# A change to a kernel

A Trainium2 kernel in raw Bass. Each change is traced through the code before it is run; then its result is given, and at the end why.

## The inputs

From the reference program:

~~~python
kernel_name = 'mk_flamingo_gated_d1_seqx_r4_c8a348'
~~~

The reference program's inputs, by name, type and shape:

~~~text
x: float32 [4, 512, 256]
ctx_1024: float32 [4, 512, 256]
g_xattn: float32 [1]
g_ffn: float32 [1]
L0_xattn_wq: float32 [1024, 256]
L0_xattn_wk: float32 [1024, 256]
L0_xattn_wv: float32 [1024, 256]
L0_xattn_wo: float32 [256, 1024]
L0_ffn_shared_up: float32 [2, 128, 256]
L0_ffn_shared_down: float32 [2, 256, 128]
L0_ffn_routed_up: float32 [16, 128, 256]
L0_ffn_routed_down: float32 [16, 256, 128]
L0_ffn_router_w: float32 [16, 256]
~~~

## The kernel

This version passes the check below. Parts that the changes do not touch are left out, as marked.

~~~python
from contextlib import ExitStack
import numpy as np
from concourse import mybir
F32 = mybir.dt.float32
F32R = mybir.dt.float32r
ALU = mybir.AluOpType
ACT = mybir.ActivationFunctionType
AX_X = mybir.AxisListType.X
P = 128
B, L, D = 4, 512, 256
H, DH, W = 16, 64, 64
QUAD = 32
ROPE_BASE = 10000.0
KC = D // P
TT = L // P
G = 4
GD = G * DH
GROUPS = H // G
UNITS = B * GROUPS
CHUNKS = UNITS * G
NS, NR, TOPK = 2, 16, 4
NE = NS + NR
SENT = 8 - TOPK
EPS = 1e-5
SCALE = float(DH) ** -0.5
MASKED = -1e30
PIECE = KC * D
WPIECES = 4 * GROUPS
RAW = 4
WARM_UP = 3
BUFS = 4
ORDER = [("k", 0), ("v", 0), ("q", 0), ("k", 1), ("q", 1), ("v", 1), ("q", 2), ("k", 2), ("v", 2), ("y", 0),
         ("q", 3), ("k", 3), ("v", 3), ("y", 1), ("y", 2), ("y", 3)]
PIECE_OF = {name: i for i, name in enumerate(ORDER)}
LO_ON_V = (0, 1, 2, 4, 6, 7, 8, 10, 12, 14, 16, 18, 20)
OPENED = 5
CLOSING = 61
WEIGHT_STEPS = {5: 9, 6: 10, 7: 11, 8: 12, 9: 13, 11: 14, 13: 15, 41: 16, 45: 17, 49: 18, 51: 19, 53: 20, 55: 21}
PRELOADED = 4
def products(stationary, moving):
    (sh, sl), (mh, ml) = stationary, moving
    return ((sh, mh), (sh, ml), (sl, mh))
def build(nc, x_d, ctx_d, gx_d, gf_d, w_d, e_d, rw_d, cos_d, sin_d, mask_d, ident_d, out_d):
    with ExitStack() as ctx:
        def sb(name, shape, dt=F32):
            return ctx.enter_context(nc.sbuf_tensor(name, shape, dt))
        def sem(name):
            return ctx.enter_context(nc.semaphore(name))
        x = sb("x", [P, B, TT, D])
        wh = sb("wh", [P, NE, PIECE], F32R)
        wl = sb("wl", [P, NE, PIECE], F32R)
        raw = sb("raw", [P, RAW, PIECE])
        xTh = [sb(f"xTh{i}", [P, KC, L], F32R) for i in range(2)]
        xTl = [sb(f"xTl{i}", [P, KC, L], F32R) for i in range(2)]
        craw = sb("craw", [P, KC, L])
        cos = sb("cos", [P, L])
        sin = sb("sin", [P, L])
        mask = sb("mask", [P, 2, P])
        ident = sb("ident", [P, P])
        xn = sb("xn", [P, TT, D])
        stats = sb("stats", [P, TT, 6])
# ... lines 62 to 104 left out
        gT_d = nc.dram_tensor("gate_scratch", (B, NR, L), F32).ap()
        ring = [ctx.enter_context(nc.psum_tensor(f"ring{i}", [P, 2, L], F32)) for i in range(2)]
        psS = [ctx.enter_context(nc.psum_tensor(f"psS{i}", [P, TT, P], F32)) for i in range(2)]
        psT = ctx.enter_context(nc.psum_tensor("psT", [P, TT, P], F32))
        psO = ctx.enter_context(nc.psum_tensor("psO", [P, L], F32))
        in_x = [sem(f"in_x{b}") for b in range(B)]
        in_x0 = [sem(f"in_x0_{half}") for half in range(2)]
        in_ctx = sem("in_ctx")
        in_ctx0 = [sem(f"in_ctx0_{kc}") for kc in range(KC)]
        in_raw = [sem(f"in_raw{i}") for i in range(RAW)]
        in_ident, in_rope = sem("in_ident"), sem("in_rope")
        in_const = sem("in_const")
        idle_set = sem("idle_set")
# ... lines 118 to 143 left out
        up_pe, f_gelu, f_mul = sem("up_pe"), sem("f_gelu"), sem("f_mul")
        f_hi, f_lo, down_pe = sem("f_hi"), sem("f_lo"), sem("down_pe")
        z_out, out_done = sem("z_out"), sem("out_done")
        def slot(i):
            return i if i < NE else i - NE
        def expert_piece(e):
            return WPIECES + e
# ... lines 151 to 180 left out
        transposed = {2 * p + 3: 2 * p for p in range(CHUNKS // 2)}
        experts = [(b, e) for b in range(B) for e in range(NE)]
        N = len(experts)
        after = {n: [] for n in range(N + 2)}
        for e in range(NS + PRELOADED, NE):
            after[e - PRELOADED].append(("w", expert_piece(e)))
        for b in range(B - 1):
            for e, kind in ((4, "stat"), (6, "norm_a"), (7, "norm_b"), (9, "xT"), (10, "r"), (11, "rexp"),
                            (12, "pick_a"), (13, "pick_b"), (15, "gT")):
                in_part = kind in ("stat", "norm_a", "norm_b", "xT")
                after[b * NE + e].append((kind, b + 1 + (B if in_part else 0)))
            after[b * NE + 15] += [("spread", 4 * (b + 1) + quarter) for quarter in range(4)]
        for b in range(B):
            after[b * NE + NE + 1].append(("z", b))
        in_ring = ("xT", "q", "k", "v", "y", "r", "gT")
        opening = [("k", 0), ("v", 0), ("q", 0), ("k", 1), ("q", 1), ("v", 1), ("q", 2)]
# ... lines 197 to 201 left out
        def banks(job):
            if job in ring_at:
                r = ring[ring_at[job] % 2]
                return [r[:, 0, :], r[:, 1, :]]
            if job == ("gT", 0):
                return [psS[0][:, :, :].rearrange("p t c -> p (t c)")]
            return [psT[:, :, :].rearrange("p t c -> p (t c)"),
                    psO[:, :]]
        def both_banks(job):
            return ring[ring_at[job] % 2]
        def rotated(kind, u, pair=1):
            if kind == "k":
                return 2 * u + pair + 1
            return pair + 1 if u == 0 else u + 2
        def joined(kind, u, pair=1):
            return 2 * u + pair + 1 if kind == "k" or u < 2 else u + 3
        def rotations(kind, u):
            if kind == "k" or u == 0:
                return [(rotated(kind, u, pair), slice(pair, pair + 1)) for pair in range(2)]
            return [(rotated(kind, u), slice(0, 2))]
        def released(job):
            kind, n = job
            return {"xT": (xT_lo, n + 1), "q": (qk_mul[0], rotated("q", n)), "k": (qk_mul[1], rotated("k", n)),
                    "v": (v_out, n + 1), "y": (y_out, n + 1),
                    "r": (r_sub, n + 1), "gT": (gT_out, n + 1)}[kind]
        def fillings(u):
            return u // 2 + 1
        def side(j):
            return 0 if j < B else (j - B) % 2
        def wait_w_lo(eng, i):
            on_v = sum(n <= i for n in LO_ON_V)
            if i in LO_ON_V:
                eng.wait_ge(w_lo_v, on_v)
            else:
                eng.wait_ge(w_lo_p, i + 1 - on_v)
        def wait_slot_free(eng, i):
            if i >= NE:
                kind, g = ORDER[slot(i)]
                eng.wait_ge(y_pe if kind == "y" else v_pe, (B - 1) * GROUPS + g + 1)
        def gated_parts(n):
            if n < NS:
                return xTh[1][:, n, :], xTl[1][:, n, :]
            return oTh[:, n % 2, :], oTl[:, n % 2, :]
        def sums(b, half):
            if b % 2:
                return ring[1][:, half, :]
            return psS[half][:, :, :].rearrange("p t c -> p (t c)")
        consts = 16 * 4
        block = ctx.enter_context(nc.Block())
        @block.sync
        def _(sp):
            def load_piece(i):
                if i >= RAW:
                    sp.wait_ge(w_hi, i - RAW + 1)
                    wait_w_lo(sp, i - RAW)
                src = w_d[i] if i < WPIECES else e_d[i - WPIECES]
                sp.dma_start(raw[:, i % RAW, :], src).then_inc(in_raw[i % RAW], 16)
            def load_ctx(b):
                sp.wait_ge(c_lo, b + 1)
                sp.dma_start(craw[:, :, :], ctx_d[b]).then_inc(in_ctx, 16)
            def shift_values(u):
                sp.wait_ge(v_out, u + 1)
                sp.dma_start(v_sh[W:P, u % 2, :, :], v_al[0:W, u % 2, :, :]).then_inc(v_in[u % 2], 16)
                sp.dma_start(v_sh[0:W, u % 2, 1:TT, :],
                             v_al[W:P, u % 2, 0:TT - 1, :]).then_inc(v_in[u % 2], 16)
            def spread_gates(n):
                b, quarter = divmod(n, 4)
                if quarter == 0:
                    sp.wait_ge(gT_out, b + 1)
                    sp.dma_start(gT_d[b], gT).then_inc(gT_dram, 16)
                    sp.wait_ge(gT_dram, 16 * (b + 1))
                for r in range(quarter * NR // 4, (quarter + 1) * NR // 4):
                    if b:
                        sp.wait_ge(f_mul, (b - 1) * NR + r + 1)
                    elif r == 0:
                        sp.wait_ge(qk_rot[0], joined("q", UNITS - 1))
                        sp.wait_ge(qk_rot[1], joined("k", UNITS - 1))
                    elif r == 4:
                        sp.wait_ge(s_pe, CHUNKS)
                        sp.wait_ge(s_exp, CHUNKS)
                    sp.dma_start(gate_bc[:, r, :],
                                 gT_d[b, r].partition_broadcast(P)).then_inc(gate_in[r], 16)
            load_piece(0)
            for kc in range(KC):
                sp.dma_start(craw[:, kc, :], ctx_d[0][:, kc, :]).then_inc(in_ctx0[kc], 16)
            for half in range(2):
                part = slice(2 * half, 2 * half + 2)
                sp.dma_start(x[:, 0, part, :], x_d[0][:, part, :]).then_inc(in_x0[half], 16)
            load_piece(1)
            sp.dma_start(ident[:, :], ident_d).then_inc(in_ident, 16)
            load_piece(2)
            sp.dma_start(cos[:, :], cos_d).then_inc(in_rope, 16)
            sp.dma_start(sin[:, :], sin_d).then_inc(in_rope, 16)
            load_piece(3)
            for dst, src in ((mask[:, :, :], mask_d), (rw[:, :, :], rw_d),
                             (gates_in[:, 0:1], gx_d.partition_broadcast(P)),
                             (gates_in[:, 1:2], gf_d.partition_broadcast(P))):
                sp.dma_start(dst, src).then_inc(in_const, 16)
            def store(b):
                for t in range(TT):
                    sp.wait_ge(z_out, TT * b + t + 1)
                    sp.dma_start(out_d[b][:, t, :], x[:, b, t, :]).then_inc(out_done, 16)
            def do(job):
                kind, n = job
                if kind == "w" and n + RAW < WPIECES + NE:
                    load_piece(n + RAW)
                elif kind == "q" and n % GROUPS == 0 and n // GROUPS + 1 < B:
                    b = n // GROUPS + 1
                    sp.dma_start(x[:, b, :, :], x_d[b]).then_inc(in_x[b], 16)
                    load_ctx(b)
                elif kind == "v":
                    shift_values(n)
                elif kind == "spread":
                    spread_gates(n)
                elif kind == "z":
                    store(n)
            for job in [("w", 0), ("w", 1), ("w", 2), ("w", 3), ("v", 0), ("w", 4), ("w", 5), ("w", 6),
                        ("q", 0), ("v", 1), ("w", 7), ("w", 8)]:
                do(job)
            for c, jobs in steps:
                for job in jobs:
                    do(job)
            for quarter in range(4):
                do(("spread", quarter))
            for n in range(2, N + 2):
                for job in after[n]:
                    do(job)
            sp.wait_ge(out_done, 16 * TT * B)
        @block.gpsimd
        def _(pool):
            links = [0]
            def link(ins):
                links[0] += 1
                ins.then_inc(pool_link, 1)
                pool.wait_ge(pool_link, links[0])
            pool.memset(idle[:, :], 0.0).then_inc(idle_set, 1)
            pool.memset(kT[:, :, :, 0:W], 0.0)
            pool.memset(v_sh[0:W, :, 0, :], 0.0)
            pool.memset(pr[:, :, NR:], -1.0)
            pool.memset(mhalf[:, :], -0.5).then_inc(pool_init, 1)
            pool.wait_ge(pool_init, 1)
            def rotate_q(n):
                part = swap[:, 0, :, :]
                pool.wait_ge(qk_swap[0], rotated("q", n))
                link(pool.tensor_tensor(part, part, sin[:, :].unsqueeze(1).to_broadcast(part.shape),
                                        ALU.mult))
                pool.wait_ge(qk_mul[0], rotated("q", n))
                pool.tensor_tensor(qT[:, n % 2, :, :], qT[:, n % 2, :, :], part,
                                   ALU.add).then_inc(qk_rot[0], 1)
            def rotate_pair(i, n, pair):
                part = swap[:, i, pair, :]
                dst = (qT, kT)[i][:, n % 2, pair, W * i:W * i + L]
                pool.wait_ge(qk_swap[i], rotated("qk"[i], n, pair))
                link(pool.tensor_tensor(part, part, sin[:, :], ALU.mult))
                pool.wait_ge(qk_mul[i], rotated("qk"[i], n, pair))
                pool.tensor_tensor(dst, dst, part, ALU.add).then_inc(qk_rot[i], 1)
            def divide(c):
                pool.wait_ge(s_inv, c + 1)
                pool.tensor_tensor(prob[:, c % BUFS, :, :], prob[:, c % BUFS, :, :],
                                   rinv[:, c % BUFS, :].unsqueeze(2).to_broadcast([P, TT, P]),
                                   ALU.mult).then_inc(s_norm, 1)
            def do(job):
                kind, n = job
                if kind == "w" and n not in LO_ON_V:
                    pool.wait_ge(w_hi, n + 1)
                    pool.tensor_tensor(wl[:, slot(n), :], raw[:, n % RAW, :],
                                       wh[:, slot(n), :].bitcast(F32),
                                       ALU.subtract).then_inc(w_lo_p, 1)
                elif kind == "ctx":
                    pool.wait_ge(c_hi, n + 2)
                    pool.tensor_tensor(xTl[1][:, :, :], craw[:, :, :], xTh[1][:, :, :].bitcast(F32),
                                       ALU.subtract).then_inc(c_lo, 1)
                elif kind == "stat":
                    pool.wait_ge(ln_stat, n + 1)
                    if n:
                        pool.wait_ge(ln_norm, n)
                    power = pool.tensor_tensor(rstd[:, :], vare[:, :], mhalf[:, :], ALU.pow)
                    if n == 0:
                        power.then_inc(ln_rstd, 1)
                        return
                    link(power)
                    pool.tensor_tensor(shift[:, :], nmean[:, :], rstd[:, :], ALU.mult).then_inc(ln_rstd, 1)
            do(("stat", 0))
            pool.wait_ge(ln_norm, 1)
            do(("w", 3))
            pool.wait_ge(in_rope, 32)
            rotate_pair(1, 0, 0)
            rotate_pair(1, 0, 1)
            rotate_pair(0, 0, 0)
            rotate_pair(0, 0, 1)
            do(("w", 5))
            divide(0)
            rotate_pair(1, 1, 0)
            divide(1)
            rotate_pair(0, 1, 0)
            rotate_pair(0, 1, 1)
            divide(2)
            rotate_pair(1, 1, 1)
            divide(3)
            for c, jobs in steps:
                u, k = divmod(c, G)
                if k == 1 and u + 1 < UNITS:
                    rotate_q(u + 1)
                if k == 2 and u + 1 < UNITS:
                    rotate_pair(1, u + 1, 0)
                divide(c - 1)
                if k == 2 and u + 1 < UNITS:
                    rotate_pair(1, u + 1, 1)
                for job in jobs:
                    do(job)
            for c in range(CLOSING - 1, CHUNKS):
                divide(c)
            for n in range(2, N + 2):
                for job in after[n]:
                    do(job)
        @block.scalar
        def _(act):
            def round_bank_pair(dst, job, ready, done):
                act.wait_ge(ready, job[1] + 1)
                two = banks(job)
                if job in ring_at:
                    act.activation(dst[:, :, :], both_banks(job)[:, :, :], ACT.Copy).then_inc(done, 1)
                else:
                    act.activation(dst[:, 0, :], two[0], ACT.Copy)
                    act.activation(dst[:, 1, :], two[1], ACT.Copy).then_inc(done, 1)
            def gelu(n):
                act.wait_ge(up_pe, n + 1)
                if n >= 2:
                    act.wait_ge(f_lo, n - 1)
                act.activation(act_g[:, n % 2, :], ring[0][:, n % 2, :],
                               ACT.Gelu).then_inc(f_gelu, 1)
            def round_gated(n):
                b, e = experts[n]
                if e < NS:
                    act.wait_ge(f_gelu, n + 1)
                else:
                    act.wait_ge(f_mul, b * NR + e - NS + 1)
                if n < NS:
                    act.wait_ge(v_pe, UNITS)
                elif n < NS + 2:
                    act.wait_ge(y_pe, UNITS)
                else:
                    act.wait_ge(down_pe, 2 * (n - 1))
                src = act_g if e < NS else act_f
                act.activation(gated_parts(n)[0], src[:, n % 2, :], ACT.Copy).then_inc(f_hi, 1)
            def expert(n):
                if 1 <= n <= N:
                    round_gated(n - 1)
                if n < N:
                    gelu(n)
            def do(job):
                kind, n = job
                if kind == "w":
                    act.wait_ge(in_raw[n % RAW], 16 * (n // RAW + 1))
                    wait_slot_free(act, n)
                    act.activation(wh[:, slot(n), :], raw[:, n % RAW, :], ACT.Copy).then_inc(w_hi, 1)
                elif kind == "ctx" and n == 0:
                    for kc in range(KC):
                        act.wait_ge(in_ctx0[kc], 16)
                        act.activation(xTh[1][:, kc, :], craw[:, kc, :], ACT.Copy).then_inc(c_hi, 1)
                elif kind == "ctx":
                    act.wait_ge(in_ctx, 16 * n)
                    act.wait_ge(v_pe, GROUPS * n)
                    act.activation(xTh[1][:, :, :], craw[:, :, :], ACT.Copy).then_inc(c_hi, 1)
                elif kind == "xT":
                    round_bank_pair(xTh[side(n)], job, xT_pe, xT_hi)
                elif kind == "v":
                    act.wait_ge(v_pe, n + 1)
                    if n >= 2:
                        act.wait_ge(oT_pe, 2 * (n - 1))
                        act.wait_ge(v_in[n % 2], 32 * (fillings(n) - 1))
                    act.activation(v_al[:, n % 2, :, :].rearrange("p t d -> p (t d)"),
                                   both_banks(job)[:, :, :].rearrange("p a n -> p (a n)"),
                                   ACT.Copy).then_inc(v_out, 1)
                elif kind == "expert":
                    expert(n)
                elif kind == "rexp":
                    act.wait_ge(r_sub, n + 1)
                    act.activation(lexp[:, :, :], lex[:, :, :], ACT.Exp).then_inc(r_exp, 1)
                elif kind in ("norm_a", "norm_b"):
                    normalise(n, kind)
            def normalise(j, kind):
                act.wait_ge(ln_rstd, j + 1)
                act.wait_ge(xT_pe, j)
                for t in range(TT // 2) if kind == "norm_a" else range(TT // 2, TT):
                    last = act.activation(xn[:, t, :], x[:, j % B, t, :], ACT.Identity,
                                          bias=shift[:, t:t + 1], scale=rstd[:, t:t + 1])
                if kind == "norm_b":
                    last.then_inc(ln_norm, 1)
            def softmax_numerator(c):
                act.wait_ge(s_max, c + 1)
                if c >= BUFS:
                    act.wait_ge(p_pe, c - BUFS + 1)
                for t in range(TT):
                    last = act.activation(prob[:, c % BUFS, t, :], sneg[c % BUFS][:, t, :], ACT.Exp,
                                          bias=nmax[:, c % 4, t:t + 1], scale=-1.0,
                                          accum_out=rsum[:, c % 4, t:t + 1])
                last.then_inc(s_exp, 1)
            def copy_transposed(c):
                act.wait_ge(p_pe, c + 1)
                if c >= 4:
                    act.wait_ge(oT_pe, c // 2 - 1)
                act.activation(pT[:, c % 4, :, :], psT[:, :, :], ACT.Copy).then_inc(p_out, 1)
            def round_att(p):
                act.wait_ge(oT_pe, p + 1)
                if p >= 2:
                    act.wait_ge(y_pe, p // 2)
                act.activation(oTh[:, p % 2, :], psO[:, :], ACT.Copy).then_inc(oT_hi, 1)
            for job in (("w", 0), ("ctx", 0), ("w", 1), ("w", 2), ("w", 3), ("xT", 0), ("w", 4), ("w", 5),
                        ("v", 0), ("w", 6)):
                do(job)
            act.wait_ge(in_const, consts)
            act.activation(tg[:, :], gates_in[:, :], ACT.Tanh).then_inc(tg_done, 1)
            act.activation(rw_parts[:, :, 0, :], rw[:, :, :], ACT.Copy).then_inc(rw_hi, 1)
            softmax_numerator(0)
            softmax_numerator(1)
            do(("w", 7))
            do(("v", 1))
            copy_transposed(0)
            copy_transposed(1)
            softmax_numerator(2)
            softmax_numerator(3)
            do(("w", 8))
            round_att(0)
            softmax_numerator(4)
            for c, jobs in steps:
                if c in transposed:
                    copy_transposed(transposed[c])
                if c in attended:
                    round_att(attended[c])
                softmax_numerator(c)
                if c in transposed:
                    copy_transposed(transposed[c] + 1)
                for job in jobs:
                    do(job)
            copy_transposed(58)
            softmax_numerator(61)
            copy_transposed(59)
            do(("rexp", 0))
            round_att(29)
            softmax_numerator(62)
            copy_transposed(60)
            softmax_numerator(63)
            copy_transposed(61)
            expert(0)
            round_att(30)
            copy_transposed(62)
            expert(1)
            copy_transposed(63)
            expert(2)
            for job in after[2]:
                do(job)
            round_att(31)
            expert(3)
            for job in after[3]:
                do(job)
            for n in range(4, N + 2):
                expert(n)
                for job in after[n]:
                    do(job)
        @block.vector
        def _(dve):
            links = [0]
            def link(ins):
                links[0] += 1
                ins.then_inc(dve_link, 1)
                dve.wait_ge(dve_link, links[0])
            def rest_bank_pair(dst, hi, job, hi_done, done):
                dve.wait_ge(hi_done, job[1] + 1)
                two = banks(job)
                if job in ring_at:
                    dve.tensor_tensor(dst[:, :, :], both_banks(job)[:, :, :], hi[:, :, :].bitcast(F32),
                                      ALU.subtract).then_inc(done, 1)
                else:
                    dve.tensor_tensor(dst[:, 0, :], two[0], hi[:, 0, :].bitcast(F32), ALU.subtract)
                    dve.tensor_tensor(dst[:, 1, :], two[1], hi[:, 1, :].bitcast(F32),
                                      ALU.subtract).then_inc(done, 1)
            def statistics(j):
# ... lines 580 to 584 left out
                for t in range(TT):
                    if j == 0 and t % 2 == 0:
                        dve.wait_ge(in_x0[t // 2], 16)
                    last = dve.bn_stats(stats[:, t, :], x[:, b, t, :])
                link(last)
# ... lines 590 to 595 left out
            def normalise_first():
                dve.wait_ge(ln_rstd, 1)
                for t in range(TT):
                    last = dve.tensor_scalar(xn[:, t, :], x[:, 0, t, :], mv[:, t, 0:1],
                                             rstd[:, t:t + 1], ALU.subtract, ALU.mult)
                last.then_inc(ln_norm, 1)
            def rotate(job, pair=None):
                kind, u = job
                i = "qk".index(kind)
                if u == 0:
                    dve.wait_ge(in_rope, 32)
                else:
                    dve.wait_ge(qk_rot[i], joined(kind, u - 1))
# ... lines 609 to 611 left out
                for done, pairs in rotations(kind, u):
                    if pair is not None and pair != pairs.start:
                        continue
                    part = both_banks(job)[:, pairs, :]
                    dve.wait_ge(qk_pe[i], rotated("q", u, pairs.start) if u == 0 else u + 2)
                    dve.stream_shuffle(swap[:, i, pairs, :], part,
                                       [(lane + QUAD // 2) % QUAD for lane in range(QUAD)]
                                       ).then_inc(qk_swap[i], 1)
                    dve.tensor_tensor(dst[:, pairs, :], part,
                                      cos[:, :].unsqueeze(1).to_broadcast(part.shape),
                                      ALU.mult).then_inc(qk_mul[i], 1)
            def router(b):
                job = ("r", b)
                by_parts = banks(job)[0][:, 0:2 * TT * NR].rearrange("p (t a e) -> p t a e", t=TT, a=2)
                dve.wait_ge(r_pe, b + 1)
                link(dve.tensor_copy(lex[:, :, :], by_parts[:, :, 0, :]))
                link(dve.tensor_tensor(lex[:, :, :], lex[:, :, :], by_parts[:, :, 1, :], ALU.add))
                link(dve.tensor_reduce(lmax[:, :], lex[:, :, :], AX_X, ALU.max))
                dve.tensor_tensor(lex[:, :, :], lex[:, :, :],
                                  lmax[:, :].unsqueeze(2).to_broadcast([P, TT, NR]),
                                  ALU.subtract).then_inc(r_sub, 1)
            def pick_a(b):
                dve.wait_ge(r_exp, b + 1)
                link(dve.tensor_reduce(lsum[:, :], lexp[:, :, :], AX_X, ALU.add))
                link(dve.reciprocal(linv[:, :], lsum[:, :]))
                if b == 0:
                    dve.wait_ge(pool_init, 1)
                link(dve.tensor_tensor(pr[:, :, 0:NR], lexp[:, :, :],
                                       linv[:, :].unsqueeze(2).to_broadcast([P, TT, NR]), ALU.mult))
                for t in range(TT):
                    last = dve.max(top[:, t, :], pr[:, t, 0:NR])
                link(last)
            def pick_b(b):
                link(dve.memset(top[:, :, TOPK:8], -1.0))
                for t in range(TT):
                    last = dve.match_replace(rep[:, t, :], top[:, t, :], pr[:, t, :], -2.0)
                link(last)
                if b:
                    dve.wait_ge(gT_pe, b)
                dve.scalar_tensor_tensor(gate[:, :, :], rep[:, :, 0:NR], -1.5, pr[:, :, 0:NR],
                                         ALU.is_lt, ALU.mult).then_inc(r_gate, 1)
            def gated(n):
                b, e = experts[n]
                r = e - NS
                dve.wait_ge(f_gelu, n + 1)
                dve.wait_ge(gate_in[r], 16 * (b + 1))
                if b == 0 and r == 0:
                    dve.wait_ge(p_pe, CHUNKS)
                dve.wait_ge(f_hi, n - 1)
                dve.tensor_tensor(act_f[:, n % 2, :], act_g[:, n % 2, :], gate_bc[:, r, :],
                                  ALU.mult).then_inc(f_mul, 1)
            def rest_gated(n):
                b, e = experts[n]
                dve.wait_ge(f_hi, n + 1)
                hi, lo = gated_parts(n)
                src = act_g if e < NS else act_f
                dve.tensor_tensor(lo, src[:, n % 2, :], hi.bitcast(F32),
                                  ALU.subtract).then_inc(f_lo, 1)
            def expert(n):
                if 1 <= n <= N:
                    rest_gated(n - 1)
                if n < N and experts[n][1] >= NS:
                    gated(n)
            def do(job):
                kind, n = job
                if kind == "w" and n in LO_ON_V:
                    dve.wait_ge(w_hi, n + 1)
                    dve.tensor_tensor(wl[:, slot(n), :], raw[:, n % RAW, :],
                                      wh[:, slot(n), :].bitcast(F32), ALU.subtract
                                      ).then_inc(w_lo_v, 1)
                elif kind == "ctx" and n == 0:
                    for kc in range(KC):
                        dve.wait_ge(c_hi, kc + 1)
                        dve.tensor_tensor(xTl[1][:, kc, :], craw[:, kc, :], xTh[1][:, kc, :].bitcast(F32),
                                          ALU.subtract).then_inc(c_lo, 1)
                elif kind == "stat":
                    statistics(n)
                elif (kind, n) == ("norm", 0):
                    normalise_first()
                elif kind == "xT":
                    rest_bank_pair(xTl[side(n)], xTh[side(n)], job, xT_hi, xT_lo)
                elif kind in "qk":
                    rotate(job)
                elif kind == "y":
                    b = n // GROUPS
                    dve.wait_ge(y_pe, n + 1)
                    if n:
                        dve.wait_ge(y_out, n)
                    else:
                        dve.wait_ge(tg_done, 1)
                    dve.scalar_tensor_tensor(x[:, b, :, :].rearrange("p t d -> p (t d)"),
                                             both_banks(job)[:, :, :].rearrange("p a n -> p (a n)"),
                                             tg[:, 0:1], x[:, b, :, :].rearrange("p t d -> p (t d)"),
                                             ALU.mult, ALU.add).then_inc(y_out, 1)
                elif kind == "r":
                    router(n)
                elif kind == "pick_a":
                    pick_a(n)
                elif kind == "pick_b":
                    pick_b(n)
                elif kind == "gT":
                    dve.wait_ge(gT_pe, n + 1)
                    if n:
                        dve.wait_ge(gT_dram, 16 * n)
                    dve.tensor_copy(gT, banks(job)[0][0:NR, :]).then_inc(gT_out, 1)
                elif kind == "expert":
                    expert(n)
                elif kind == "z":
                    for t in range(TT):
                        dve.wait_ge(down_pe, 2 * NE * (n + 1) - 1 + t // 2)
                        dve.scalar_tensor_tensor(x[:, n, t, :], sums(n, t // 2)[:, t % 2 * D:t % 2 * D + D],
                                                 tg[:, 1:2], x[:, n, t, :],
                                                 ALU.mult, ALU.add).then_inc(z_out, 1)
            def score_max(c):
                dve.wait_ge(s_pe, c + 1)
                if c == 0:
                    dve.wait_ge(in_const, consts)
                if c >= BUFS:
                    dve.wait_ge(s_exp, c - BUFS + 1)
                for t in range(TT):
                    last = dve.tensor_tensor_reduce(sneg[c % BUFS][:, t, :], psS[c % 2][:, t, :],
                                                    mask[:, min(t, 1), :], -SCALE, -MASKED * 1e3,
                                                    ALU.add, ALU.min, nmax[:, c % 4, t:t + 1])
                last.then_inc(s_max, 1)
            def invert(c):
                dve.wait_ge(s_exp, c + 1)
                if c >= BUFS:
                    dve.wait_ge(s_norm, c - BUFS + 1)
                dve.reciprocal(rinv[:, c % BUFS, :], rsum[:, c % BUFS, :]).then_inc(s_inv, 1)
            def rest_att(p):
                dve.wait_ge(oT_hi, p + 1)
                dve.tensor_tensor(oTl[:, p % 2, :], psO[:, :], oTh[:, p % 2, :].bitcast(F32),
                                  ALU.subtract).then_inc(oT_lo, 1)
            for job in (("w", 0), ("ctx", 0), ("stat", 0), ("w", 1), ("w", 2), ("norm", 0)):
                do(job)
            rotate(("k", 0), 0)
            do(("xT", 0))
            rotate(("k", 0), 1)
            do(("w", 4))
            rotate(("q", 0))
            rotate(("k", 1), 0)
            score_max(0)
            score_max(1)
            rotate(("k", 1), 1)
            invert(0)
            rotate(("q", 1))
            invert(1)
            do(("w", 6))
            score_max(2)
            score_max(3)
            invert(2)
            do(("w", 7))
            invert(3)
            rest_att(0)
            score_max(4)
            score_max(5)
            rotate(("q", 2))
            do(("w", 8))
            for c, jobs in steps:
                if c == G + 3:
                    dve.wait_ge(rw_hi, 1)
                    dve.tensor_tensor(rw_parts[:, :, 1, :], rw[:, :, :],
                                      rw_parts[:, :, 0, :].bitcast(F32), ALU.subtract).then_inc(rw_lo, 1)
                if c % 2 == 0:
                    score_max(c)
                    score_max(c + 1)
                invert(c - 1)
                if c in attended:
                    rest_att(attended[c])
                for job in jobs:
                    do(job)
            invert(60)
            router(0)
            score_max(62)
            score_max(63)
            invert(61)
# ... lines 788 to 810 left out
        def _(pe):
            def product(out, stationary, moving, start=True, stop=True, check=False):
                n = len(stationary)
                for i, (s, m) in enumerate(zip(stationary, moving)):
                    for j, (a, b) in enumerate(products(s, m)):
                        last = pe.matmul(out, a, b, start=start and i == 0 and j == 0,
                                         stop=stop and i == n - 1 and j == 2,
                                         skip_group_check=check)
                return last
            def weights(i):
                pe.wait_ge(w_hi, i + 1)
                wait_w_lo(pe, i)
            def cols(i, a, n):
                return wh[:, slot(i), a:a + n], wl[:, slot(i), a:a + n]
            def keep_warm(count):
                bank = psS[0][:, :, :].rearrange("p t c -> p (t c)")
                for _ in range(count):
                    pe.matmul(bank, idle[:, 0:P], idle[:, :],
                              start=True, stop=True)
            def claim(job):
                if job == last_y:
                    pe.wait_ge(*released(ring_jobs[-1]))
                elif job in ring_at:
                    at = ring_jobs.index(job)
                    if at >= 2:
                        pe.wait_ge(*released(ring_jobs[at - 2]))
                elif job[0] == "xT" and job[1]:
                    pe.wait_ge(p_out, CHUNKS)
                    pe.wait_ge(oT_lo, CHUNKS // 2)
                    if job[1] > B + 1:
                        pe.wait_ge(gT_out, job[1] - B)
                elif job[0] == "r":
                    pe.wait_ge(xT_lo, B + job[1] + 1)
                elif job == ("gT", 0):
                    pe.wait_ge(s_max, CHUNKS)
                elif job[0] == "gT":
                    pe.wait_ge(r_sub, job[1] + 1)
            def up(n):
                b, e = experts[n]
                i = expert_piece(e)
                if b == 0:
                    weights(i)
                if n < 2:
                    pe.wait_ge(*released(("r", 0)))
                else:
                    pe.wait_ge(f_gelu, n - 1)
                if e == 0:
                    pe.wait_ge(xT_lo, B + b + 1)
                X = side(B + b)
                product(ring[0][:, n % 2, :], [cols(i, kc * P, P) for kc in range(KC)],
                        [(xTh[X][:, kc, :], xTl[X][:, kc, :]) for kc in range(KC)]
                        ).then_inc(up_pe, 1)
            def down(n):
                b, e = experts[n]
                i = expert_piece(e)
                pe.wait_ge(f_lo, n + 1)
                if e == 0:
                    if b >= 2:
                        pe.wait_ge(z_out, TT * (b - 1))
                    elif b:
                        pe.wait_ge(*released(last_y))
                    else:
                        pe.wait_ge(s_max, CHUNKS)
                        pe.wait_ge(gT_out, 1)
                hi, lo = gated_parts(n)
                for t in range(TT):
                    half, at = t // 2, (t % 2) * D
                    last = product(sums(b, half)[:, at:at + D],
                                   [(hi[:, t * P:(t + 1) * P], lo[:, t * P:(t + 1) * P])],
                                   [cols(i, D, D)], start=(e == 0 and t % 2 == 0), stop=(e == NE - 1),
                                   check=True)
                    if t % 2:
                        last.then_inc(down_pe, 1)
            def expert(n):
                if n < N - 1:
                    up(n)
                if n == N - 2:
                    up(n + 1)
                if n >= 4:
                    down(n - 2)
            def do(job):
                kind, n = job
                if kind not in in_ring:
                    return
                claim(job)
                two = banks(job)
                if kind == "xT":
                    if n == 0:
                        pe.wait_ge(in_ident, 16)
                    pe.wait_ge(ln_norm, n + 1)
                    for kc in range(KC):
                        for t in range(TT):
                            last = pe.transpose(two[kc][:, t * P:(t + 1) * P],
                                                xn[:, t, kc * P:(kc + 1) * P], ident[:, :])
                    last.then_inc(xT_pe, 1)
                elif kind in "qk":
                    b, g = divmod(n, GROUPS)
                    i = PIECE_OF[kind, g]
                    weights(i)
                    if kind == "q":
                        pe.wait_ge(xT_lo, b + 1)
                    elif n:
                        pe.wait_ge(c_lo, b + 2)
                    X = 0 if kind == "q" else 1
                    for half in range(2):
                        for kc in range(KC):
                            if (kind, n, half) == ("k", 0, 0):
                                pe.wait_ge(c_lo, kc + 1)
                            last = product(two[half], [cols(i, kc * D + half * P, P)],
                                           [(xTh[X][:, kc, :], xTl[X][:, kc, :])],
                                           start=kc == 0, stop=kc == KC - 1)
                        if n == 0 or half:
                            last.then_inc(qk_pe["qk".index(kind)], 1)
                elif kind == "v":
                    b, g = divmod(n, GROUPS)
                    i = PIECE_OF["v", g]
                    weights(i)
                    pe.wait_ge(c_lo, b + 2)
                    for t in range(TT):
                        last = product(two[t // 2][:, (t % 2) * GD:(t % 2 + 1) * GD],
                                       [(xTh[1][:, kc, t * P:(t + 1) * P],
                                         xTl[1][:, kc, t * P:(t + 1) * P]) for kc in range(KC)],
                                       [cols(i, kc * D, D) for kc in range(KC)])
                    last.then_inc(v_pe, 1)
                elif kind == "y":
                    i = PIECE_OF["y", n % GROUPS]
                    weights(i)
                    pe.wait_ge(oT_lo, 2 * (n + 1))
                    for t in range(TT):
                        last = product(two[t // 2][:, (t % 2) * D:(t % 2 + 1) * D],
                                       [(oTh[:, j, t * P:(t + 1) * P], oTl[:, j, t * P:(t + 1) * P])
                                        for j in range(2)],
                                       [cols(i, j * D, D) for j in range(2)])
                    last.then_inc(y_pe, 1)
                elif kind == "r":
                    pe.wait_ge(rw_lo, 1)
                    pe.wait_ge(xT_lo, B + n + 1)
                    X = side(B + n)
                    for t in range(TT):
                        for kc in range(KC):
                            for part in (xTh[X], xTl[X]):
                                last = pe.matmul(two[0][:, t * 2 * NR:(t + 1) * 2 * NR],
                                                 part[:, kc, t * P:(t + 1) * P],
                                                 rw_parts[:, kc, :, :].rearrange("p a e -> p (a e)"),
                                                 start=kc == 0 and part is xTh[X],
                                                 stop=kc == KC - 1 and part is xTl[X])
                    last.then_inc(r_pe, 1)
                elif kind == "gT":
                    pe.wait_ge(r_gate, n + 1)
                    for t in range(TT):
                        last = pe.transpose(two[0][0:NR, t * P:(t + 1) * P], gate[:, t, :], ident[:, :])
                    last.then_inc(gT_pe, 1)
            def scores(c):
# ... lines 964 to 968 left out
                for blk in range(L // W):
                    t, e = divmod(blk, 2)
                    for odd in range(2):
                        rows = slice(odd * DH, odd * DH + DH)
                        last = pe.matmul(psS[odd][e * W:(e + 1) * W, t, :],
                                         qT[rows, u % 2, h // 2, blk * W:(blk + 1) * W],
# ... lines 975 to 978 left out
            def transpose_probs(c):
                pe.wait_ge(s_norm, c + 1)
                if c:
                    pe.wait_ge(p_out, c)
                for t in range(TT):
                    last = pe.transpose(psT[:, t, :], prob[:, c % BUFS, t, :], ident[:, :])
                last.then_inc(p_pe, 1)
            def values(p):
# ... lines 987 to 1057 left out
_OUT = ((B, L, D), "float32")
def tables():
# ... lines 1060 to 1062 left out
    ang = ang[:, row % DH // QUAD * (QUAD // 2) + row % (QUAD // 2)].T
    cos = np.ascontiguousarray(np.cos(ang).astype(np.float32))
    sin = np.sin(ang).astype(np.float32) * np.where(row % QUAD < QUAD // 2, -1, 1).astype(np.float32)[:, None]
    r = np.arange(P)[:, None] % W
    c = np.arange(P)[None, :]
    seen = np.where(c < W, c >= r, c - W <= r)
    first = seen & ~((np.arange(P)[:, None] < W) & (c < W))
    mask = np.stack([np.where(m, 0.0, MASKED) for m in (first, seen)], 1).astype(np.float32)
    return cos, np.ascontiguousarray(sin), mask, np.eye(P, dtype=np.float32)
def kernel(x, ctx_1024, g_xattn, g_ffn, L0_xattn_wq, L0_xattn_wk, L0_xattn_wv, L0_xattn_wo,
           L0_ffn_shared_up, L0_ffn_shared_down, L0_ffn_routed_up, L0_ffn_routed_down,
# ... lines 1074 to 1076 left out
    def a(v):
        return np.asarray(v)
# ... lines 1079 to 1086 left out
    w = np.stack([by_kind[kind][g] for kind, g in ORDER])
    up = np.concatenate([a(L0_ffn_shared_up), a(L0_ffn_routed_up)]).reshape(NE, P, KC, P)
    up = up.transpose(0, 3, 2, 1).reshape(NE, P, D)
    down = np.concatenate([a(L0_ffn_shared_down), a(L0_ffn_routed_down)]).transpose(0, 2, 1)
    e = np.concatenate([up, down], 2)
    rw = a(L0_ffn_router_w).reshape(NR, KC, P).transpose(2, 1, 0)
    cos, sin, mask, ident = tables()
    arrays = dict(x=xt, ctx=ct, gx=a(g_xattn), gf=a(g_ffn), w=w, e=e, rw=rw, cos=cos, sin=sin,
                  mask=mask, ident=ident)
    arrays = {f"in_{k}": np.ascontiguousarray(v) for k, v in arrays.items()}
    nc = bacc.Bacc("TRN2", target_bir_lowering=False, num_devices=1)
    args = [nc.dram_tensor(k, v.shape, F32, kind="ExternalInput").ap() for k, v in arrays.items()]
    args.append(nc.dram_tensor("out", (B, P, TT, D), F32, kind="ExternalOutput").ap())
# ... lines 1100 to 1103 left out
~~~

## The check

Each version is built for the chip and then run in the instruction-level simulator with its race detector on. The run must end, and the outputs must be finite and agree with the reference within bounds. A version can fail by a data race, a semaphore race, a deadlock, NaN or inf, wrong values, a read of memory that it has not written, or a refusal by the build. The simulator fills memory that was never written with NaN and refuses most reads of bytes that still belong to an earlier tile. The race detector takes semaphore waits and drains, with what follows from them, as order. Queue order serves between TensorE's matmuls and transposes, except in the row-tile case below; on another engine it does not order a compute instruction's write after an earlier compute instruction's read, whatever the distance. It also counts as data races, when nothing orders them, two engines on one PSUM bank and 32-partition quadrant, reads included; two matmuls from different row tiles of one tiling mode into one bank and quadrant; and two Pool instructions in which different Q7 cores both read or both write the same 16 partitions, the cores being counted from each operand's start partition. A wait on an engine's compute instruction covers its earlier compute instructions. Most reads of SBUF or PSUM bytes last written under another tensor's name are refused, padding included.

## Change 1, to the kernel above

~~~diff
--- before.py
+++ after.py
@@ -284,14 +284,8 @@
             load_piece(0)
             for kc in range(KC):
                 sp.dma_start(craw[:, kc, :], ctx_d[0][:, kc, :]).then_inc(in_ctx0[kc], 16)
-            for half in range(2):
-                part = slice(2 * half, 2 * half + 2)
-                sp.dma_start(x[:, 0, part, :], x_d[0][:, part, :]).then_inc(in_x0[half], 16)
             load_piece(1)
-            sp.dma_start(ident[:, :], ident_d).then_inc(in_ident, 16)
             load_piece(2)
-            sp.dma_start(cos[:, :], cos_d).then_inc(in_rope, 16)
-            sp.dma_start(sin[:, :], sin_d).then_inc(in_rope, 16)
             load_piece(3)
             for dst, src in ((mask[:, :, :], mask_d), (rw[:, :, :], rw_d),
                              (gates_in[:, 0:1], gx_d.partition_broadcast(P)),
@@ -441,7 +435,7 @@
                 elif n < NS + 2:
                     act.wait_ge(y_pe, UNITS)
                 else:
-                    act.wait_ge(down_pe, 2 * (n - 1))
+                    act.wait_ge(down_pe, TT * (n - 1))
                 src = act_g if e < NS else act_f
                 act.activation(gated_parts(n)[0], src[:, n % 2, :], ACT.Copy).then_inc(f_hi, 1)
             def expert(n):
@@ -507,6 +501,12 @@
                 if p >= 2:
                     act.wait_ge(y_pe, p // 2)
                 act.activation(oTh[:, p % 2, :], psO[:, :], ACT.Copy).then_inc(oT_hi, 1)
+            for half in range(2):
+                part = slice(2 * half, 2 * half + 2)
+                act.dma_start(x[:, 0, part, :], x_d[0][:, part, :]).then_inc(in_x0[half], 16)
+            act.dma_start(ident[:, :], ident_d).then_inc(in_ident, 16)
+            act.dma_start(cos[:, :], cos_d).then_inc(in_rope, 16)
+            act.dma_start(sin[:, :], sin_d).then_inc(in_rope, 16)
             for job in (("w", 0), ("ctx", 0), ("w", 1), ("w", 2), ("w", 3), ("xT", 0), ("w", 4), ("w", 5),
                         ("v", 0), ("w", 6)):
                 do(job)
@@ -718,7 +718,7 @@
                     expert(n)
                 elif kind == "z":
                     for t in range(TT):
-                        dve.wait_ge(down_pe, 2 * NE * (n + 1) - 1 + t // 2)
+                        dve.wait_ge(down_pe, TT * (NE * (n + 1) - 1) + t + 1)
                         dve.scalar_tensor_tensor(x[:, n, t, :], sums(n, t // 2)[:, t % 2 * D:t % 2 * D + D],
                                                  tg[:, 1:2], x[:, n, t, :],
                                                  ALU.mult, ALU.add).then_inc(z_out, 1)
@@ -879,8 +879,7 @@
                                    [(hi[:, t * P:(t + 1) * P], lo[:, t * P:(t + 1) * P])],
                                    [cols(i, D, D)], start=(e == 0 and t % 2 == 0), stop=(e == NE - 1),
                                    check=True)
-                    if t % 2:
-                        last.then_inc(down_pe, 1)
+                    last.then_inc(down_pe, 1)
             def expert(n):
                 if n < N - 1:
                     up(n)
~~~

### Trace

1. The diff, hunk by hunk.
 a. Sync queue: two loads of `x[:, 0, part, :]` (`in_x0`), one of `ident` (`in_ident`), and `cos` and `sin` (`in_rope`) are removed.
 b. `round_gated`: the wait on `down_pe` goes from `2 * (n - 1)` to `TT * (n - 1)`.
 c. Scalar queue: the same five loads are added before its first job.
 d. Vector "z": the wait goes from `2 * NE * (n + 1) - 1 + t // 2` to `TT * (NE * (n + 1) - 1) + t + 1`. It guards the reads of `sums(n, t // 2)`.
 e. `down`: `last.then_inc(down_pe, 1)` loses its `if t % 2`, so it fires four times per expert.

2. Hunks a and c, contents. Is every load kept, with the same destination, source and semaphore? `in_x0[0]` and `in_x0[1]` each get 16, `in_ident` gets 16, and `in_rope` gets 16 twice. No removed line carried a wait. The consumers printed are `dve.wait_ge(in_x0[t // 2], 16)`, `pe.wait_ge(in_ident, 16)`, `pool.wait_ge(in_rope, 32)` and `dve.wait_ge(in_rope, 32)`. Each asks for the full count. Two transfers share `in_rope`, but 32 is the whole total, so no partial sum can meet it. The loads are F32 to F32 between DRAM and SBUF, without cast or accumulate, which an ACT-issued DMA may do.

3. Hunk c, ordering. Could the scalar queue block before issuing these loads? They precede `do(("w", 0))`, whose `act.wait_ge(in_raw[0], 16)` is the queue's first wait. The loads wait for nothing, so no cycle can contain them. Does any other access touch these bytes early? `x[:, 0]` is read by vector statistics behind `in_x0`. The sync queue writes only `x[:, b]` for b of 1 and up. The ACT normalisation of batch 0's second pass stands behind `ln_rstd`, which follows from vector work that read `x`. `cos` and `sin` are read on vector and Pool behind 32. `ident` is first read by ("xT", 0), behind its 16. The move is sound.

4. Hunk e, totals. Old count: 2 per expert, 144 over N = 72 experts. New count: 4 per expert, 288. Which printed waits use `down_pe`? Only `round_gated` and "z", and both are changed. Lines 987 to 1057 are left out and hold the closing part of the PE stream; they are not guessed at.

5. Hunk b, arithmetic. `gated_parts(n)` for n >= 2 gives `oTh[:, n % 2, :]`, so from n = 4 on, where this wait applies, expert n overwrites what `down(n - 2)` read. Downs 0 to n-2 are n-1 experts, hence 4(n-1) increments. For n = 4 the wait is 12, the end of `down(2)`; for n = 18 it is 68, the end of `down(16)`; for n = 71 it is 280, the end of `down(69)`. The old values 6, 34 and 140 marked the same points. The buffer reuse stays ordered, and the PE reaches `down(n - 2)` without needing `f_hi` of n, so no new cycle appears.

6. Hunk d, arithmetic. For batch 0: `TT * 17 + t + 1` gives 69, 70, 71, 72 for t = 0, 1, 2, 3. These are the four increments of `down(17)`, experts 0 to 16 having given 68. For batch 3: 4 * 71 + t + 1 gives 285 to 288, and 288 is the total. All are reachable, so there is no hang. Does value t + 1 cover the columns read? For t = 0 the read is `sums(0, 0)[:, 0:256]`, completed by increment 69. The data value is final there.

7. Hunk d, banks. What does the PE do while vector reads at 69? `sums(0, 0)` is `psS[0]` flattened. `psS[i]` is [128, 4, 128] F32, or 2048 bytes per partition, exactly one bank. In `down(17)`, t = 0 and t = 1 both have `half` = 0: t = 0 writes columns 0:256 and t = 1 writes columns 256:512 of that same bank. The stationary operand is `hi[:, t * P:(t + 1) * P]`, 128 columns, so the output covers all 128 partitions and all four quadrants.
 The old wait for t = 0 and t = 1 was 35, the increment after t = 1, when the bank was finished. The new wait for t = 0 is 69, raised before the t = 1 matmuls complete. Nothing stands between t = 0 and t = 1 in the PE loop: the waits of `down` (`f_lo`, and for e == 0 the `z_out` family) come before the loop. The three t = 1 matmuls of `product` therefore write `psS[0]` while vector reads it.

8. Does another wait order vector after t = 1? The "z" job of batch 0 is in `after[19]`. Before it, vector's `expert(19)` runs `rest_gated(18)`, which waits for `f_hi` >= 19. That ACT step waited for `down_pe` >= 68, which is `down(16)` only. `experts[19]` is (1, 1), so `gated` is not called. `rest_gated(18)` brings nothing of `down(17)`. The earlier waits bring less. `x` itself carries no PE access. In the opposite direction, does the PE wait for the read of t = 0 before t = 1? Its wait on `z_out` is in `down` for b >= 2 and e == 0 only, so no.
 The pair is unordered. The Trainium skill's PSUM page says that a TensorE write and a VectorE read in one bank and quadrant at once is a collision even on disjoint columns, and that guarding must be by bank rather than by address. The check counts it as a data race.

9. Other trips. For t = 1 the wait is 70, after the last write of bank half 0, so it is clean. For t = 2 the wait is 71, while t = 3 writes the same bank of half 1: the same conflict. Batches 1 and 3 use `ring[1][:, half, :]`. `ring[1]` is [128, 2, 512] F32, two banks, one per half, so t = 0 against t = 1 conflicts again. The later reuse of these banks by the next batches is still fenced: `z_out` >= `TT * (b - 1)` covers the reads for b >= 2, and b = 1 uses `ring[1]` while b = 0 is being read from `psS`.

10. Weighing. The loads moved to the scalar queue close, and the counts of `down_pe` agree everywhere printed, so neither a hang nor a wrong value is expected. The accumulated columns are final at each wait, so numbers alone would be right. The one fault is the finer signal: the vector read for t even shares its PSUM bank with the PE's writes for t + 1, with no order between them. It is met first at the end of batch 0, `down(17)`, and does not hang on a left-out line. The forecast is a data race on `psS[0]`.

Verdict before the run: it fails with a data race (chance of passing: 4 in 100).

### Result

The version failed with a data race.

~~~text
PsumBankConflict: PSUM bank conflict (core 0): DVE READ(psS0) and the earlier PE WRITE(psS0) both use PSUM bank 4, partitions 0-31, and nothing orders them: the earlier instruction is PE instruction #2854 and engine DVE is only synchronized with PE instructions through #2851.
Prior Instruction I-7329 :  PE Matmult out=[dt.float32@psS0_set+256:[[512, 128], [1, 256]]] in=[dt.float32r@wh_set+7936:[[9216, 128], [1, 256]], dt.float32r@oTl_set+640:[[1024, 128], [1, 128]]] start_tensor_calc=False stop_tensor_calc=True tile_size=(128, 128) tile_position=(0, 0)  update:S[down_pe]++1
Current Instruction I-3374 : DVE TensorScalarPtr wait:S[down_pe]>=69 out=[dt.float32@x_set:[[4096, 128], [1, 256]]] in=[dt.float32@psS0_set:[[512, 128], [1, 256]], dt.float32@tg_set+1:[[2, 128], [1, 1]], dt.float32@x_set:[[4096, 128], [1, 256]]] op0=AluOpType.mult reverse0=False op1=AluOpType.add reverse1=False apply_transpose=False is_tensor_scalar_addr=False is_scalar_tensor_tensor=True is_tensor_tensor_scan=False negate_second_output=False  update:S[z_out]++1
~~~

## Trying a fix

Steps 7 to 9 found this fault: the DVE read of `psS0` waits for `down_pe` >= 69, while PE instruction #2854 writes `psS0_set+256`, the t = 1 columns of bank 4. The repair must wait for the whole bank in every batch.

~~~diff
--- before.py
+++ after.py
@@ -719,5 +719,5 @@
                 elif kind == "z":
                     for t in range(TT):
-                        dve.wait_ge(down_pe, TT * (NE * (n + 1) - 1) + t + 1)
+                        dve.wait_ge(down_pe, TT * (NE * (n + 1) - 1) + 2 * (t // 2) + 2)
                         dve.scalar_tensor_tensor(x[:, n, t, :], sums(n, t // 2)[:, t % 2 * D:t % 2 * D + D],
                                                  tg[:, 1:2], x[:, n, t, :],
~~~

For batch 0 the waits become 70, 70, 72, 72, the ends of the two banks in `down(17)`; for batch 3 they are 286, 286, 288, 288, within the total of 288. `ring[1]` gets the same cover. The increments per product and the loads on the scalar queue stay. No wait exceeds what the old one marked, so no new cycle is expected. What remains is a left-out line that uses `down_pe`, or a second fault hidden behind the first. Chance of passing: 94 in 100.

The patched version passed the check.

The run confirms that with the waits at 70, 70, 72 and 72 nothing flagged remains; the patched version was not run on a chip. The patch cures the fault. It gives up the early read for even t: the four waits of "z" mark the same points of `down` as before the change, and no printed wait ends on the increment of an even t, though the new thresholds count it. The moved loads stay. No run tested them alone.

## Why change 1 failed

The deciding rule, in the Trainium skill's PSUM page and in the check, is that order is owed per bank and quadrant, not per column. Before the change, `2 * NE * (n + 1) - 1 + t // 2` protected these reads: for t = 0 and 1 it was 35, raised only after the t = 1 product. By that page a chip would be harmed if the accesses overlap: `PSUM_COLLISION`, status 1004, and wrong data for the reader even at disjoint columns. Not run on a chip.

The trace in hindsight. Step 7 decided it, and step 8, which showed that vector's other waits reach only `down(16)`, closed the way out; both hold. The patched version keeps the loads on the scalar queue and the wait `TT * (n - 1)`, so both pass in the simulator alongside the repair, and the `down_pe` counts fit despite the left-out lines named in step 4. Step 9's further conflicts, t = 2 against t = 3 and the `ring[1]` batches, were not reported by a run of their own. The repaired wait removes them too, since each read then follows both writes of its half.

To carry over. When a semaphore signal on PSUM results is made finer, check that every TensorE write to the same bank and quadrant is still ordered before the waiting access or after it, not only the writes to the columns that it reads.
